# A change to a kernel

A Trainium2 kernel in raw Bass. Each change is traced through the code before it is run; then its result is given, and at the end why.

## The inputs

From the reference program:

~~~python
kernel_name = 'mk_gnn_ffn_d1_gnn_r8_0d0028'
~~~

The reference program's inputs, by name, type and shape:

~~~text
x: float32 [1250, 512]
src: int32 [20000]
dst: int32 [20000]
L0_gnn_W_l: float32 [512, 512]
L0_gnn_b_l: float32 [512]
L0_gnn_W_r: float32 [512, 512]
L0_gnn_gamma: float32 [512]
L0_gnn_beta: float32 [512]
L0_ffn_gate_w: float32 [4, 512]
L0_ffn_gate_b: float32 [4]
L0_ffn_ln1_w: float32 [4, 512]
L0_ffn_ln1_b: float32 [4, 512]
L0_ffn_in_proj_w: float32 [4, 1536, 512]
L0_ffn_in_proj_b: float32 [4, 1536]
L0_ffn_out_proj_w: float32 [4, 512, 512]
L0_ffn_out_proj_b: float32 [4, 512]
L0_ffn_ln2_w: float32 [4, 512]
L0_ffn_ln2_b: float32 [4, 512]
L0_ffn_mlp_w1: float32 [4, 256, 512]
L0_ffn_mlp_b1: float32 [4, 256]
L0_ffn_mlp_w2: float32 [4, 512, 256]
L0_ffn_mlp_b2: float32 [4, 512]
~~~

## The kernel

This version passes the check below. Parts that the changes do not touch are left out, as marked.

~~~python
from contextlib import ExitStack
import concourse.bass as bass
from concourse import mybir
F32 = mybir.dt.float32
F16 = mybir.dt.float16
I32 = mybir.dt.int32
ALU = mybir.AluOpType
ACT = mybir.ActivationFunctionType
AX = mybir.AxisListType
N = 1250
D = 512
P = 128
TT = 125
NT = N // TT
NB = 5
BW = N // NB
KC = D // P
E_EDGES = 20000
NCH = E_EDGES // TT
G = 8
NG = NCH // G
GS = 5
GH = G // 2
EPS = 1e-5
NE = 4
LB = 256
LW = NB * LB
DS = D + 2
BIG = 32768.0
LIST = 1536
H = 8
HD = D // H
HID = 256
NTL = LW // P
W_QKV = 0
W_OUT = KC * 3 * D
W_1 = W_OUT + KC * D
W_2 = W_1 + KC * HID
WCOLS = W_2 + HID // P * D
WP = 1024
WB = 5
NWP = WCOLS // WP
QKV_P, OUT_P, W1_P = (W_OUT - W_QKV) // WP, W_1 // WP, W_2 // WP
L1W, L1B, BQ, BK, BV, L2W, L2B, B1 = 0, 4, 8, 12, 16, 20, 24, 28
NPAR = 30
MARK = HD
SHIFT = 96
NPB = 4
FAR = -30000.0
class Tally:
    def __init__(self, engine, name, start=0):
        self.engine = engine
        self.reg = engine.alloc_register(name)
        engine.reg_mov(self.reg, start)
        self.off = 0
    def at(self, k):
        return self.engine.snap(self.reg) + (self.off + k)
    def skip(self, n):
        self.off += n
    def settle(self):
        if self.off:
            self.engine.reg_add(self.reg, self.reg, self.off)
        self.off = 0
def spans_of(nb):
    return [(c0, min(512, nb * LB - c0)) for c0 in range(0, nb * LB, 512)]
def scores_beside(nx, i):
    first = nx // 6 if nx > 4 else nx // 4
    return [k for k in (2 * (i - first), 2 * (i - first) + 1) if 0 <= k < nx]
def row_beside(nx):
    return min(nx - 1, nx // 6 + nx // 2 + 3)
def settle(self):
        if self.off:
            self.engine.reg_add(self.reg, self.reg, self.off)
        self.off = 0
def settle(tallies):
    for t in tallies:
        t.settle()
def program(nc, x, src, dst, gnn_w, gnn_par, gate_w, gate_b, ew, epar_d, erow, out):
    stack = ExitStack()
    with stack:
        def sem(name):
            return stack.enter_context(nc.semaphore(name))
        def sb(name, shape, dt, where=None):
            return (where or stack).enter_context(nc.sbuf_tensor(name, shape, dt))
        def dram(name, shape, dt):
            return nc.dram_tensor(name, shape, dt, kind="Internal").ap()
        marks_dram = dram("marks_dram", (NE, 2, 2, LW), F16)
        es = dram("es", (NE * LIST, D), F32)
        x2_dram = dram("x2_dram", (N, D), F32)
        lists = dram("lists", (NE * LIST, DS), F32)
        ident = sb("ident", [P, P], F32)
        nblocks = sb("nblocks", [1, NE], I32)
        slots = sb("slots", [TT, NT, 2], I32)
        probs = sb("probs", [TT, NT, 2], F32)
        x2_mem = sb("x2_mem", [P, NTL * DS], F32)
        x2 = x2_mem[0:TT, 0:NT * D].rearrange("p (t d) -> p t d", t=NT)
        w_raw = x2_mem[:, 0:2 * KC * D]
        banks = [stack.enter_context(nc.psum_tensor(f"bank{i}", [P, 512], F32)) for i in range(8)]
# ... lines 99 to 112 left out
        iota = sb("iota", [TT, N], F16, gnn)
# ... lines 114 to 145 left out
        q_hi = sb("q_hi", [P, 2, LW], F16)
        k_hi = sb("k_hi", [P, 2, LW], F16)
        v_head = sb("v_head", [P, 2, NTL, P], F32)
        zero_row = sb("zero_row", [P, D], F32)
        l2half = sb("l2half", [P, NTL], F32)
        route = ExitStack()
        rows = sb("rows", [TT, NT, DS], F32, route)
# ... lines 153 to 166 left out
        gap = sb("gap", [TT, 4, NT], F32, route)
        tri = sb("tri", [TT, TT], F16, route)
        ones_r = sb("ones_r", [TT, P], F16, route)
        before = sb("before", [TT, 2, NE, NT], F32, route)
        tile_sum = sb("tile_sum", [P, 2, NE, NT], F32, route)
        tile_base = sb("tile_base", [P, 2, NE, NT + 1], F32, route)
# ... lines 173 to 193 left out
        v_stat = x2_mem[:, :].rearrange("p (t d) -> p t d", t=NTL)
        v_rows = v_stat[:, :, 0:D]
        probs_t = sb("probs_t", [P, NPB, 512], F32)
        oT = [sb(f"oT{i}", [P, H // 2, LW], F16) for i in range(2)]
        n2 = sb("n2", [P, 2, D], F32)
        t32 = sb("t32", [P, 2, 512], F32)
        halves = sb("halves", [P, 2, 2, LW], F16)
        row_par = sb("row_par", [P, 2, D], F32)
        den = sb("den", [P, LW], F32)
        o_pair = sb("o_pair", [P, LW], F32)
        mx = sb("mx", [P, 2, NTL, 3], F32)
        neg_max = sb("neg_max", [P, 2, NTL], F16)
        l2st = sb("l2st", [P, NTL, 6], F32)
        l2mv = sb("l2mv", [P, NTL, 2], F32)
        l2r = sb("l2r", [P, NTL], F32)
        pp, sbk, stb, pvb = banks[0:2], banks[2:4], banks[4:6], banks[6:8]
        s_x = [sem(f"s_xin{t}") for t in range(NT)]
        s_edges = sem("s_edges")
        s_gw = sem("s_gw")
# ... lines 213 to 254 left out
        s_x2out = sem("s_x2out")
# ... lines 256 to 260 left out
        s_idle = sem("s_idle")
# ... lines 262 to 266 left out
        s_rp = sem("s_rp")
        s_nr = [sem(f"s_nr{b}") for b in range(NB)]
        s_xr = sem("s_xr")
        s_es = [sem(f"s_es{b}") for b in range(NB)]
        s_esz = sem("s_esz")
        s_stored = sem("s_stored")
        s_econst = sem("s_econst")
        s_pp = sem("s_pp")
        s_taken = sem("s_taken")
# ... lines 276 to 287 left out
        s_xb = sem("s_xb")
        s_l2v = sem("s_l2v")
        s_l2r = sem("s_l2r")
        s_n1 = sem("s_n1")
        s_n2 = sem("s_n2")
        s_fin = sem("s_fin")
        s_g = [sem(f"s_g{i}") for i in range(2)]
        s_xy = [sem(f"s_xy{i}") for i in range(2)]
        s_y = sem("s_y")
        s_yout = [sem(f"s_yout{i}") for i in range(2)]
        s_gate = sem("s_gate")
        s_rmv = sem("s_rmv")
        s_rr = sem("s_rr")
# ... lines 301 to 317 left out
        s_logit = sem("s_logit")
        w_r = w_raw.rearrange("p (m c n) -> p m c n", m=2, c=KC)
        x_t = x.rearrange("(t p) d -> p t d", p=TT)
        x2d_t = x2_dram.rearrange("(t p) d -> p t d", p=TT)
        b_at = [banks[6], banks[7]]
        ab = [banks[0:3], banks[3:6]]
        A_COLS = [(0, 512), (512, 512), (1024, N - 1024)]
        AT_COLS = [(0, 4), (4, 4), (8, 2)]
        block = stack.enter_context(nc.Block())
        @block.sync
        def _(sp):
            def load_piece(e, p):
                if isinstance(e, int):
                    if p >= WB:
                        sp.wait_ge(s_elo, p - WB + 1)
                    rows_of_e = ew[e:e + 1, :, :]
                else:
                    rows_of_e = ew[bass.ds(nc.s_assert_within(e, 0, NE - 1), 1), :, :]
                    sp.wait_ge(s_elo, e * NWP + (p - WB + 1))
                sp.dma_start(w_stage[:, p % WB, :], rows_of_e[:, :, p * WP:(p + 1) * WP].rearrange(
                    "a p n -> (a p) n")).then_inc(s_wst[p % WB], 16)
# ... lines 339 to 347 left out
                sp.dma_start(x_again[:, t % 2, :], x_t[:, t, :]).then_inc(s_xagain[t % 2], 16)
            for t in range(NT):
                sp.wait_ge(s_x2, t + 1)
                sp.dma_start(x2d_t[:, t, :], x2[:, t, :]).then_inc(s_x2out, 16)
            sp.dma_start(gate[:, :], gate_w.partition_broadcast(TT)).then_inc(s_gate, 16)
            sp.dma_start(gate_bias[:, :], gate_b.partition_broadcast(TT)).then_inc(s_gate, 16)
            for p in range(QKV_P):
                load_piece(0, p)
            sp.wait_ge(s_marks, 1)
            sp.dma_start(marks_dram, marks[:, :, :, :]).then_inc(s_marksout, 16)
            sp.wait_ge(s_x2out, 16 * NT)
            sp.wait_ge(s_marksout, 16)
            sp.wait_ge(s_scat, 16 * (2 * NT + 2 * NE))
            sp.sem_inc(s_routed, 1)
            taken = Tally(sp, "sp_taken", 2)
            stored = [Tally(sp, f"sp_stored{b}", 16) for b in range(NB)]
            for b in range(NB):
                sp.sem_inc(s_es[b], 16)
            sp.dma_start(epar[:, :, :], epar_d).then_inc(s_epar, 16)
            sp.wait_ge(s_nblocks, 1)
            sp.wait_ge(s_econst, 9)
            def expert_sp(e, nb):
                for b in range(nb):
                    list_rows = lists[bass.ds(e * LIST + b * LB, LB), :].rearrange("(t p) d -> p t d", p=P)
                    sp.wait_ge(s_es[b], stored[b].at(0))
                    sp.sem_inc(s_idle, 1)
                    sp.dma_start(v_stat[:, 2 * b:2 * b + 2, :],
                                 list_rows).then_inc(s_nr[b], 16)
                for side, m in enumerate((q_hi, k_hi)):
                    for hd in range(2):
                        sp.dma_start(m[MARK:MARK + 2, hd, :], marks_dram[bass.ds(e, 1), side, :, :].rearrange(
                            "a r n -> (a r) n")).then_inc(s_mk, 16)
                sp.dma_start(row_par[:, :, :], erow[bass.ds(e, 1), :, :].partition_broadcast(P)).then_inc(s_rp, 16)
                for p in range(QKV_P, NWP):
                    load_piece(e, p)
                with sp.If(e < NE - 1):
                    for p in range(WB):
                        load_piece(e + 1, p)
                sp.dma_start(es[bass.ds(e * LIST + nb * LB, LIST - nb * LB), :].rearrange("(i p) d -> p i d", p=P),
                             zero_row[:, :].unsqueeze(1).broadcast_to([P, (LIST - nb * LB) // P, D])
                             ).then_inc(s_esz, 16)
                list_rows = lists[bass.ds(e * LIST, nb * LB), 0:D].rearrange("(t p) d -> p t d", p=P)
                sp.wait_ge(s_vh, e * H + H)
                sp.sem_inc(s_idle, 1)
                sp.dma_start(v_rows[:, 0:2 * nb, :], list_rows).then_inc(s_xr, 16)
                with sp.If(e < NE - 1):
                    for p in range(WB, QKV_P):
                        load_piece(e + 1, p)
                nt, ns = 2 * nb, len(spans_of(nb))
                taken.skip(4 * nt + 2 * H * ns + 2 * ns)
                for b in range(nb):
                    es_rows = es[bass.ds(e * LIST + b * LB, LB), :].rearrange("(t p) d -> p t d", p=P)
                    sp.wait_ge(s_taken, taken.at(2 * b + 2))
                    sp.sem_inc(s_idle, 1)
                    sp.dma_start(es_rows, v_rows[:, 2 * b:2 * b + 2, :]).then_inc(s_es[b], 16)
                    stored[b].skip(16)
                taken.skip(nt)
                for r in [taken] + stored:
                    r.settle()
            with sp.Fori(0, NE) as e:
                sp.wait_ge(s_fin, e + 1)
                nb_e = sp.value_load(nblocks[0:1, bass.ds(e, 1)], min_val=1, max_val=NB)
                for nb in range(1, NB + 1):
                    with sp.If(nb_e == nb):
                        expert_sp(e, nb)
            for b in range(NB):
                sp.wait_ge(s_es[b], stored[b].at(0))
                sp.sem_inc(s_idle, 1)
            sp.wait_ge(s_esz, 16 * NE)
            sp.sem_inc(s_stored, 1)
            def x2_again(t):
                sp.dma_start(t32[0:TT, t % 2, :], x2d_t[:, t, :]).then_inc(s_xy[t % 2], 16)
            x2_again(0)
            x2_again(1)
            for t in range(NT):
                sp.wait_ge(s_y, t + 1)
                sp.dma_start(out.rearrange("(t p) d -> p t d", p=TT)[:, t, :], n2[0:TT, t % 2, :]
                             ).then_inc(s_yout[t % 2], 16)
                if t + 2 < NT:
                    x2_again(t + 2)
            for i in range(2):
                sp.wait_ge(s_yout[i], 16 * (NT // 2))
        @block.gpsimd
        def _(pool):
            def low_weights(e, p):
                cols = slice(p * WP, (p + 1) * WP)
                pool.wait_ge(s_ehi, e * NWP + (p + 1))
                nc.gpsimd.tensor_tensor(w16[:, 1, cols], w_stage[:, p % WB, :], w16[:, 0, cols],
                                        ALU.subtract).then_inc(s_elo, 1)
            nc.gpsimd.memset(ident[:, :], 0.0).then_inc(s_pch, 1)
            nc.gpsimd.memset(half[:, :], -0.5).then_inc(s_pch, 1)
# ... lines 439 to 486 left out
            nc.gpsimd.iota(list0[:, :, :], pattern=[[LIST, NE], [0, NT]], base=0, channel_multiplier=0,
                           allow_small_or_imprecise_dtypes=True).then_inc(s_tri, 1)
            nc.gpsimd.iota(pad_iota[:, :, :], pattern=[[LIST, NE], [P, 2]], base=0, channel_multiplier=1,
                           allow_small_or_imprecise_dtypes=True).then_inc(s_tri, 1)
            nc.gpsimd.iota(pos[:, :], pattern=[[1, LW]], base=0, channel_multiplier=0,
                           allow_small_or_imprecise_dtypes=True).then_inc(s_tri, 1)
            pool.wait_ge(s_rpch, 2)
            nc.gpsimd.affine_select(out=tri[:, :], in_=tri[:, :], compare_op=ALU.is_gt, fill=0.0,
                                    base=0, pattern=[[1, TT]], channel_multiplier=-1).then_inc(s_tri, 1)
            pool.wait_ge(s_rmv, 1)
            nc.gpsimd.tensor_tensor(rrstd[:, :], rmv[:, :, 1], minus_half[:, :], ALU.pow).then_inc(s_rr, 1)
            nc.gpsimd.memset(zeros[:, :], 0.0).then_inc(s_zero, 1)
            pool.wait_ge(s_rmv, 2)
            nc.gpsimd.tensor_tensor(rows[:, :, D + 1], rmv[:, :, 1], minus_half[:, :], ALU.pow).then_inc(s_rr, 1)
            for p in range(QKV_P):
                low_weights(0, p)
            nc.gpsimd.tensor_copy(ident_h[:, :], ident[:, :]).then_inc(s_econst, 1)
            nc.gpsimd.memset(q_hi[:, :, :], 0.0).then_inc(s_econst, 1)
            nc.gpsimd.memset(k_hi[:, :, :], 0.0).then_inc(s_econst, 1)
            nc.gpsimd.memset(v_head[:, :, :, :], 1.0).then_inc(s_econst, 1)
            nc.gpsimd.memset(l2half[:, :], -0.5).then_inc(s_econst, 1)
            nc.gpsimd.memset(zero_row[:, :], 0.0).then_inc(s_econst, 1)
            pool.wait_ge(s_econst, 6)
            nc.gpsimd.memset(k_hi[SHIFT:SHIFT + 1, :, :], 1.0).then_inc(s_econst, 3)
            pool.wait_ge(s_econst, 9)
            pool.wait_ge(s_slots, 1)
            pool.wait_ge(s_rn, 1)
            pool.wait_ge(s_rr, 2)
            for t in range(NT):
                for k in range(2):
                    nc.gpsimd.indirect_dma_start(
                        out=lists, out_offset=bass.IndirectOffsetOnAxis(ap=slots[:, t, k:k + 1], axis=0),
                        in_=rows[:, t, :], in_offset=None, bounds_check=NE * LIST - 1,
                        oob_is_err=False).then_inc(s_scat, 16)
            pool.wait_ge(s_zero, 1)
            pool.wait_ge(s_pads, 1)
            for e in range(NE):
                for i in range(2):
                    nc.gpsimd.indirect_dma_start(
                        out=lists, out_offset=bass.IndirectOffsetOnAxis(ap=pad_row[:, e, i:i + 1], axis=0),
                        in_=zeros[:, :], in_offset=None, bounds_check=NE * LIST - 1,
                        oob_is_err=False).then_inc(s_scat, 16)
            pool.wait_ge(s_routed, 1)
            taken = Tally(pool, "pool_taken", 2)
            summed = Tally(pool, "pool_summed", 4)
            normed = Tally(pool, "pool_normed", 0)
            def expert_pool(e, nb):
                spans, nt = spans_of(nb), 2 * nb
                ns = len(spans)
                taken.skip(2 * nt)
                pool.wait_ge(s_taken, taken.at(0))
                taken.settle()
                def copy_values(j, hd):
                    nc.gpsimd.tensor_copy(v_head[:, hd, 0:nt, hd * HD:(hd + 1) * HD],
                                          v_rows[:, 0:nt, bass.ds(j * P + hd * HD, HD)]).then_inc(s_vh, 1)
                def after_head():
                    summed.skip(ns * nt)
                    pool.wait_ge(s_pv, summed.at(0))
                    pool.sem_inc(s_idle, 1)
                for hd in range(2):
                    nc.gpsimd.tensor_copy(v_head[:, hd, 0:nt, hd * HD:(hd + 1) * HD], v_rows[:, 0:nt, hd * HD:(hd + 1) * HD]
                                          ).then_inc(s_vh, 1)
                for p in range(QKV_P, NWP):
                    low_weights(e, p)
                summed.settle()
                with nc.gpsimd.Fori(0, H // 2 - 1) as j:
                    after_head()
                    copy_values(j + 1, 0)
                    after_head()
                    copy_values(j + 1, 1)
                    summed.settle()
                summed.skip(2 * ns * nt)
                pool.wait_ge(s_xr, e * 16 + 16)
                pool.wait_ge(s_rp, e * 16 + 16)
                for t in range(nt):
                    nc.gpsimd.tensor_tensor(v_rows[:, t, :], v_rows[:, t, :], row_par[:, 0, :],
                                            ALU.add).then_inc(s_xb, 1)
                with nc.gpsimd.If(e < NE - 1):
                    for p in range(QKV_P // 2):
                        low_weights(e + 1, p)
                pool.wait_ge(s_l2v, e + 1)
                nc.gpsimd.tensor_tensor(l2r[:, 0:nt], l2mv[:, 0:nt, 1], l2half[:, 0:nt], ALU.pow).then_inc(s_l2r, 1)
                with nc.gpsimd.If(e < NE - 1):
                    for p in range(QKV_P // 2, QKV_P):
                        low_weights(e + 1, p)
                for t in range(nt):
                    pool.wait_ge(s_n2, normed.at(t + 1))
                    nc.gpsimd.tensor_tensor(v_rows[:, t, :], v_rows[:, t, :], row_par[:, 1, :],
                                            ALU.add).then_inc(s_xb, 1)
                normed.skip(nt)
                taken.skip(8 * ns * 2 + 3 * nt + 2 * ns)
                for r in (taken, normed, summed):
                    r.settle()
            with nc.gpsimd.Fori(0, NE) as e:
                nb_e = nc.gpsimd.value_load(nblocks[0:1, bass.ds(e, 1)], min_val=1, max_val=NB)
                for nb in range(1, NB + 1):
                    with nc.gpsimd.If(nb_e == nb):
                        expert_pool(e, nb)
            pool.wait_ge(s_stored, 1)
            for t in range(NT):
                if t >= 2:
                    pool.wait_ge(s_y, t - 1)
                for k in range(2):
                    nc.gpsimd.indirect_dma_start(
                        out=probs_t[0:TT, 2 * (t % 2) + k, :], out_offset=None, in_=es,
                        in_offset=bass.IndirectOffsetOnAxis(ap=slots[:, t, k:k + 1], axis=0),
                        bounds_check=NE * LIST - 1, oob_is_err=False).then_inc(s_g[t % 2], 16)
        @block.scalar
        def _(act):
            def high_weights(e, p):
                act.wait_ge(s_wst[p % WB], e * (16 * NWP // WB) + 16 * (p // WB + 1))
                nc.scalar.copy(w16[:, 0, p * WP:(p + 1) * WP], w_stage[:, p % WB, :]).then_inc(s_ehi, 1)
# ... lines 599 to 611 left out
            def copy_rows(t, u):
                act.wait_ge(s_arow, t + 1)
                for k, (c0, cn) in enumerate(A_COLS):
                    last = nc.scalar.copy(a_row[:, u, c0:c0 + cn], ab[u][k][0:TT, 0:cn])
                last.then_inc(s_acopy, 1)
# ... lines 617 to 702 left out
                def copy_maxima(hd):
                    for s, (c0, cn) in enumerate(spans):
                        act.wait_ge(s_pp, filled.at(s + 1))
                        nc.scalar.copy(q_hi[SHIFT:SHIFT + 1, hd, c0:c0 + cn],
                                       pp[(hd * ns + s) % 2][0:1, 0:cn]).then_inc(s_taken, 1)
                    filled.skip(ns)
# ... lines 709 to 772 left out
        def _(pe):
# ... lines 774 to 888 left out
            PASSES = [(0, 0), (1, 0), (0, 1)]
            def product(bank, lhs, rhs, chunks):
                for n, (a, b) in enumerate(PASSES):
                    for c in range(chunks):
                        last = nc.tensor.matmul(bank, lhs(a, c), rhs(b, c), start=(n == 0 and c == 0),
                                                stop=(n == 2 and c == chunks - 1))
                return last
            def turn(rows_of, t):
                for c in range(KC):
                    last = nc.tensor.transpose(pp[t % 2][:, c * P:(c + 1) * P], rows_of[:, c * P:(c + 1) * P],
                                               ident[:, :])
                last.then_inc(s_pp, 1)
# ... lines 901 to 1057 left out
        def _(dve):
            chain = [0]
            def link(ins):
                chain[0] += 1
                ins.then_inc(s_dch, 1)
                dve.wait_ge(s_dch, chain[0])
# ... lines 1064 to 1157 left out
            for t in range(NT):
# ... lines 1159 to 1162 left out
                nc.vector.tensor_tensor(x2[:, t, :], banks[2 + t % 2][0:TT, :], x_again[:, t % 2, :],
                                        ALU.add).then_inc(s_x2, 1)
            def row_stats(src_rows, stage):
                for t in range(NT):
                    last = nc.vector.bn_stats(rst6[:, t, :], src_rows(t)).then_inc(s_rst, 1)
                for t in range(NT):
                    dve.wait_ge(s_rst, stage * NT + t + 1)
                    last = nc.vector.bn_aggr(rmv[:, t, :], rst6[:, t, :])
                link(last)
                nc.vector.tensor_scalar(rmv[:, :, 1], rmv[:, :, 1], EPS, None, ALU.add).then_inc(s_rmv, 1)
                dve.wait_ge(s_rr, stage + 1)
            dve.wait_ge(s_x2, NT)
            row_stats(lambda t: x2[:, t, :], 0)
            for t in range(NT):
                nc.vector.tensor_scalar(rows[:, t, 0:D], x2[:, t, :], rmv[:, t, 0:1], rrstd[:, t:t + 1],
                                        ALU.subtract, ALU.mult).then_inc(s_xf, 1)
            dve.wait_ge(s_xf, NT)
            row_stats(lambda t: rows[:, t, 0:D], 1)
            nc.vector.tensor_copy(rows[:, :, D], rmv[:, :, 0]).then_inc(s_rn, 1)
            dve.wait_ge(s_gate, 32)
            for t in range(NT):
# ... lines 1184 to 1214 left out
            link(last)
            nc.vector.tensor_tensor(gap[:, 0, :], best[:, 1, :], best[:, 0, :], ALU.subtract).then_inc(s_gap, 1)
            dve.wait_ge(s_ex, 1)
            link(nc.vector.tensor_scalar(gap[:, 2, :], gap[:, 1, :], 1.0, None, ALU.add))
            link(nc.vector.reciprocal(gap[:, 3, :], gap[:, 2, :]))
            nc.vector.tensor_copy(probs[:, :, 0], gap[:, 3, :])
            nc.vector.tensor_tensor(probs[:, :, 1], gap[:, 1, :], gap[:, 3, :], ALU.mult)
            dve.wait_ge(s_pref, 1)
            dve.wait_ge(s_tot, 1)
            nc.vector.tensor_copy(before[:, :, :, :].rearrange("p k e t -> p (k e t)"),
# ... lines 1225 to 1241 left out
            link(last)
            nc.vector.tensor_copy(slots[:, :, :].rearrange("p t k -> p k t"), slot_f[:, :, :]).then_inc(s_slots, 1)
            link(nc.vector.tensor_tensor(total[:, :], tile_base[:, 0, :, NT], tile_base[:, 1, :, NT], ALU.add))
            link(nc.vector.tensor_tensor(pad_f[:, :, :], pad_iota[:, :, :],
                                         total[:, :].unsqueeze(2).broadcast_to([P, NE, 2]), ALU.add))
            nc.vector.tensor_copy(pad_row[:, :, :], pad_f[:, :, :]).then_inc(s_pads, 1)
            link(nc.vector.memset(blocks_f[:, 0, :], 1.0))
            for b in range(1, NB):
                link(nc.vector.tensor_scalar(blocks_f[:, 1, :], total[0:1, :], float(b * LB), None, ALU.is_gt))
                link(nc.vector.tensor_tensor(blocks_f[:, 0, :], blocks_f[:, 0, :], blocks_f[:, 1, :], ALU.add))
            nc.vector.tensor_copy(nblocks[:, :], blocks_f[:, 0, :]).then_inc(s_nblocks, 1)
            dve.wait_ge(s_rr, 2)
            nc.vector.tensor_tensor(own[:, 0, :], tile_base[0:NE, 0, :, NT], ident[0:NE, 0:NE], ALU.mult)
            link(nc.vector.tensor_tensor(own[:, 1, :], total[0:NE, :], ident[0:NE, 0:NE], ALU.mult))
            link(nc.vector.tensor_reduce(bound[:, :], own[:, :, :], AX.X, ALU.add))
# ... lines 1257 to 1260 left out
            nc.vector.tensor_scalar(marks[:, 1, :, :], in_grp[:, :, :], BIG, -BIG, ALU.mult,
                                    ALU.add).then_inc(s_marks, 1)
            dve.wait_ge(s_nblocks, 1)
            dve.wait_ge(s_routed, 1)
            dve.wait_ge(s_epar, 16)
            dve.wait_ge(s_econst, 9)
            dve.sem_inc(s_split, 2)
            dve.sem_inc(s_mx, 2)
            dve.sem_inc(s_oT, 1)
            dve.sem_inc(s_fin, 1)
            filled = Tally(dve, "dve_ppfilled", 0)
            taken = Tally(dve, "dve_taken", 2)
            seconds = Tally(dve, "dve_seconds", 0)
            steps = Tally(dve, "dve_steps", 0)
# ... lines 1275 to 1281 left out
            def step(ins):
                ins.then_inc(s_ech, 1)
                steps.skip(1)
                dve.wait_ge(s_ech, steps.at(0))
            def split_columns(t, count_at):
                dve.wait_ge(s_taken, taken.at(count_at))
                cols = slice(t * P, (t + 1) * P)
                src_t = t32[:, t % 2, :].rearrange("p (c n) -> p c n", c=KC)
                step(nc.vector.tensor_copy(hT[0][:, :, cols], src_t))
                nc.vector.tensor_tensor(hT[1][:, :, cols], src_t, hT[0][:, :, cols],
                                        ALU.subtract).then_inc(s_split, 1)
            def expert_dve(e, nb):
                spans, nt = spans_of(nb), 2 * nb
                ns = len(spans)
                nx = ns * nt
                for t in range(nt + 2):
                    if t < nt:
                        if t % 2 == 0:
                            dve.wait_ge(s_nr[t // 2], loaded[t // 2].at(16))
                            loaded[t // 2].skip(16)
                        nc.vector.tensor_scalar(v_rows[:, t, :], v_rows[:, t, :], v_stat[:, t, D:D + 1],
                                                v_stat[:, t, D + 1:D + 2], ALU.subtract, ALU.mult).then_inc(s_n1, 1)
                    if t >= 2:
                        split_columns(t - 2, t - 1)
                splits.skip(nt)
                taken.skip(2 * nt)
                filled.skip(2 * nt)
                for r in counts:
# ... lines 1310 to 1375 left out
                def finish(j):
                    divide(j, ns - 1)
                    on.skip(2 * ns)
                    heads.skip(ns)
# ... lines 1380 to 1409 left out
                filled.skip(2 * H * ns)
                seconds.skip(1)
                dve.wait_ge(s_oT, heads.at(0))
                for t in range(nt):
                    dve.wait_ge(s_xb, biased.at(t + 1))
                    dve.wait_ge(s_pp, filled.at(t + 1))
                    nc.vector.tensor_tensor(v_rows[:, t, :], pp[t % 2][:, :], v_rows[:, t, :],
                                            ALU.add).then_inc(s_taken, 1)
                    if t > 0:
                        dve.wait_ge(s_taken, taken.at(t))
                        nc.vector.bn_stats(l2st[:, t - 1, :], v_rows[:, t - 1, :])
                dve.wait_ge(s_taken, taken.at(nt))
                step(nc.vector.bn_stats(l2st[:, nt - 1, :], v_rows[:, nt - 1, :]))
                dve.sem_inc(s_idle, 1)
# ... lines 1424 to 1441 left out
                for k in range(2 * ns):
                    hc, (c0, cn) = k // ns, spans[k % ns]
                    dve.wait_ge(s_taken, taken.at(k + 1))
                    step(nc.vector.tensor_copy(hid[0][:, hc, c0:c0 + cn], t32[:, k % 2, 0:cn]))
                    nc.vector.tensor_tensor(hid[1][:, hc, c0:c0 + cn], t32[:, k % 2, 0:cn],
                                            hid[0][:, hc, c0:c0 + cn], ALU.subtract).then_inc(s_split, 1)
                taken.skip(2 * ns)
                filled.skip(2 * ns)
                for t in range(nt):
                    dve.wait_ge(s_xb, biased.at(t + 1))
                    dve.wait_ge(s_pp, filled.at(t + 1))
                    last = nc.vector.tensor_tensor(v_rows[:, t, :], pp[t % 2][:, :], v_rows[:, t, :],
                                                   ALU.add).then_inc(s_taken, 1)
                biased.skip(nt)
                taken.skip(nt)
                filled.skip(nt)
                dve.wait_ge(s_taken, taken.at(0))
                dve.sem_inc(s_fin, 1)
                splits.skip(nt + 2 * ns)
                for r in counts:
                    r.settle()
            splits = Tally(dve, "dve_splits", 2)
            loaded = [Tally(dve, f"dve_loaded{b}", 0) for b in range(NB)]
            counts += [splits] + loaded
            with nc.vector.Fori(0, NE) as e:
                nb_e = nc.vector.value_load(nblocks[0:1, bass.ds(e, 1)], min_val=1, max_val=NB)
                step(nc.vector.tensor_copy(ep[:, :].unsqueeze(1), epar[:, bass.ds(e, 1), :]))
                nc.vector.tensor_scalar(ep[:, BQ:BK], ep[:, BQ:BK], HD ** -0.5, None, ALU.mult).then_inc(s_ep, 1)
                steps.settle()
                for nb in range(1, NB + 1):
                    with nc.vector.If(nb_e == nb):
                        expert_dve(e, nb)
            for t in range(NT):
                dve.wait_ge(s_xy[t % 2], 16 * (t // 2 + 1))
                dve.wait_ge(s_g[t % 2], 32 * (t // 2 + 1))
                if t >= 2:
                    dve.wait_ge(s_yout[t % 2], 16 * (t // 2))
                y = n2[0:TT, t % 2, :]
                step(nc.vector.scalar_tensor_tensor(y, probs_t[0:TT, 2 * (t % 2), :], probs[:, t, 0:1],
                                                    t32[0:TT, t % 2, :], ALU.mult, ALU.add))
                nc.vector.scalar_tensor_tensor(y, probs_t[0:TT, 2 * (t % 2) + 1, :], probs[:, t, 1:2], y,
                                               ALU.mult, ALU.add).then_inc(s_y, 1)
_INS = ['x', 'src', 'dst', 'gnn_w', 'gnn_par', 'gate_w', 'gate_b', 'ew', 'epar', 'erow']
_OUTS = [((N, D), 'float32')]
def kernel(**inputs):
    import numpy as _np
    import concourse.bacc as _bacc
    from concourse import mybir as _mybir
    from concourse.bass_utils import run_bass_kernel_spmd as _run
    def chunked(v):
        return v.reshape(-1, P).T
    def by_chunk(w):
        w = w.transpose(0, 2, 1)
        return w.reshape(NE, -1, P, w.shape[2]).transpose(0, 2, 1, 3).reshape(NE, P, -1)
    a = {k: _np.asarray(v) for k, v in inputs.items()}
    lay = {
        'x': a['x'],
        'src': a['src'].reshape(NCH, TT).T,
        'dst': a['dst'].reshape(NCH, TT).T,
        'gnn_w': _np.concatenate([a[k].T.reshape(KC, P, D).transpose(1, 0, 2).reshape(P, KC * D)
                                  for k in ('L0_gnn_W_l', 'L0_gnn_W_r')], 1),
        'gnn_par': _np.stack([chunked(a[k]) for k in ('L0_gnn_b_l', 'L0_gnn_gamma', 'L0_gnn_beta')], 1),
        'gate_w': a['L0_ffn_gate_w'],
        'gate_b': a['L0_ffn_gate_b'].reshape(1, NE),
        'ew': _np.concatenate([by_chunk(a['L0_ffn_' + k]) for k in ('in_proj_w', 'out_proj_w', 'mlp_w1', 'mlp_w2')], 2),
        'epar': _np.concatenate([a['L0_ffn_' + k].reshape(NE, -1, P).transpose(2, 0, 1) for k in (
            'ln1_w', 'ln1_b', 'in_proj_b', 'ln2_w', 'ln2_b', 'mlp_b1')], 2),
        'erow': _np.stack([a['L0_ffn_out_proj_b'], a['L0_ffn_mlp_b2']], 1),
    }
    nc = _bacc.Bacc("TRN2", target_bir_lowering=False, num_devices=1)
    arrays, args = {}, []
    for name in _INS:
        v = _np.ascontiguousarray(lay[name])
        arrays[f"in_{name}_dram"] = v
        args.append(nc.dram_tensor(f"in_{name}_dram", v.shape, _mybir.dt.from_np(v.dtype), kind="ExternalInput").ap())
    for i, (shape, dtype) in enumerate(_OUTS):
        dt = _mybir.dt.from_np(_np.dtype(dtype))
        args.append(nc.dram_tensor(f"out_{i}_dram", shape, dt, kind="ExternalOutput").ap())
    program(nc, *args)
    r = _run(nc, [arrays], core_ids=[0])
    return r.results[0]["out_0_dram"]
~~~

## The check

Each version is built for the chip and then run in the instruction-level simulator with its race detector on. The run must end, and the outputs must be finite and agree with the reference within bounds. A version can fail by a data race, a semaphore race, a deadlock, NaN or inf, wrong values, a read of memory that it has not written, or a refusal by the build. The simulator fills memory that was never written with NaN and refuses most reads of bytes that still belong to an earlier tile.

## Change 1, to the kernel above

~~~diff
--- before.py
+++ after.py
@@ -25,7 +25,8 @@
 NE = 4
 LB = 256
 LW = NB * LB
-DS = D + 2
+DS = D + 5
+NOT_A_ROW = 4096.0
 BIG = 32768.0
 LIST = 1536
 H = 8
@@ -85,13 +86,11 @@
         def dram(name, shape, dt):
             return nc.dram_tensor(name, shape, dt, kind="Internal").ap()
         marks_dram = dram("marks_dram", (NE, 2, 2, LW), F16)
-        es = dram("es", (NE * LIST, D), F32)
-        x2_dram = dram("x2_dram", (N, D), F32)
         lists = dram("lists", (NE * LIST, DS), F32)
         ident = sb("ident", [P, P], F32)
         nblocks = sb("nblocks", [1, NE], I32)
         slots = sb("slots", [TT, NT, 2], I32)
-        probs = sb("probs", [TT, NT, 2], F32)
+        first_n = sb("first_n", [P, NE], F32)
         x2_mem = sb("x2_mem", [P, NTL * DS], F32)
         x2 = x2_mem[0:TT, 0:NT * D].rearrange("p (t d) -> p t d", t=NT)
         w_raw = x2_mem[:, 0:2 * KC * D]
@@ -146,7 +145,6 @@
         q_hi = sb("q_hi", [P, 2, LW], F16)
         k_hi = sb("k_hi", [P, 2, LW], F16)
         v_head = sb("v_head", [P, 2, NTL, P], F32)
-        zero_row = sb("zero_row", [P, D], F32)
         l2half = sb("l2half", [P, NTL], F32)
         route = ExitStack()
         rows = sb("rows", [TT, NT, DS], F32, route)
@@ -197,15 +195,21 @@
         oT = [sb(f"oT{i}", [P, H // 2, LW], F16) for i in range(2)]
         n2 = sb("n2", [P, 2, D], F32)
         t32 = sb("t32", [P, 2, 512], F32)
-        halves = sb("halves", [P, 2, 2, LW], F16)
         row_par = sb("row_par", [P, 2, D], F32)
-        den = sb("den", [P, LW], F32)
-        o_pair = sb("o_pair", [P, LW], F32)
         mx = sb("mx", [P, 2, NTL, 3], F32)
         neg_max = sb("neg_max", [P, 2, NTL], F16)
         l2st = sb("l2st", [P, NTL, 6], F32)
         l2mv = sb("l2mv", [P, NTL, 2], F32)
         l2r = sb("l2r", [P, NTL], F32)
+        place = sb("place", [P, NTL], F32)
+        share = sb("share", [P, 3, NTL], F32)
+        token = sb("token", [P, NTL], I32)
+        attention = ExitStack()
+        halves = sb("halves", [P, 2, 2, LW], F16, attention)
+        den = sb("den", [P, LW], F32, attention)
+        o_pair = sb("o_pair", [P, LW], F32, attention)
+        attention.close()
+        total_rows = sb("total_rows", [P, NTL, D], F32)
         pp, sbk, stb, pvb = banks[0:2], banks[2:4], banks[4:6], banks[6:8]
         s_x = [sem(f"s_xin{t}") for t in range(NT)]
         s_edges = sem("s_edges")
@@ -267,9 +271,13 @@
         s_rp = sem("s_rp")
         s_nr = [sem(f"s_nr{b}") for b in range(NB)]
         s_xr = sem("s_xr")
-        s_es = [sem(f"s_es{b}") for b in range(NB)]
-        s_esz = sem("s_esz")
-        s_stored = sem("s_stored")
+        s_probs = sem("s_probs")
+        s_first = sem("s_first")
+        s_attended = sem("s_attended")
+        s_token = sem("s_token")
+        s_share = sem("s_share")
+        s_run = sem("s_run")
+        s_back_out = sem("s_back_out")
         s_econst = sem("s_econst")
         s_pp = sem("s_pp")
         s_taken = sem("s_taken")
@@ -291,10 +299,7 @@
         s_n1 = sem("s_n1")
         s_n2 = sem("s_n2")
         s_fin = sem("s_fin")
-        s_g = [sem(f"s_g{i}") for i in range(2)]
-        s_xy = [sem(f"s_xy{i}") for i in range(2)]
         s_y = sem("s_y")
-        s_yout = [sem(f"s_yout{i}") for i in range(2)]
         s_gate = sem("s_gate")
         s_rmv = sem("s_rmv")
         s_rr = sem("s_rr")
@@ -318,7 +323,7 @@
         s_logit = sem("s_logit")
         w_r = w_raw.rearrange("p (m c n) -> p m c n", m=2, c=KC)
         x_t = x.rearrange("(t p) d -> p t d", p=TT)
-        x2d_t = x2_dram.rearrange("(t p) d -> p t d", p=TT)
+        out_t = out.rearrange("(t p) d -> p t d", p=TT)
         b_at = [banks[6], banks[7]]
         ab = [banks[0:3], banks[3:6]]
         A_COLS = [(0, 512), (512, 512), (1024, N - 1024)]
@@ -348,7 +353,7 @@
                 sp.dma_start(x_again[:, t % 2, :], x_t[:, t, :]).then_inc(s_xagain[t % 2], 16)
             for t in range(NT):
                 sp.wait_ge(s_x2, t + 1)
-                sp.dma_start(x2d_t[:, t, :], x2[:, t, :]).then_inc(s_x2out, 16)
+                sp.dma_start(out_t[:, t, :], x2[:, t, :]).then_inc(s_x2out, 16)
             sp.dma_start(gate[:, :], gate_w.partition_broadcast(TT)).then_inc(s_gate, 16)
             sp.dma_start(gate_bias[:, :], gate_b.partition_broadcast(TT)).then_inc(s_gate, 16)
             for p in range(QKV_P):
@@ -359,18 +364,12 @@
             sp.wait_ge(s_marksout, 16)
             sp.wait_ge(s_scat, 16 * (2 * NT + 2 * NE))
             sp.sem_inc(s_routed, 1)
-            taken = Tally(sp, "sp_taken", 2)
-            stored = [Tally(sp, f"sp_stored{b}", 16) for b in range(NB)]
-            for b in range(NB):
-                sp.sem_inc(s_es[b], 16)
             sp.dma_start(epar[:, :, :], epar_d).then_inc(s_epar, 16)
             sp.wait_ge(s_nblocks, 1)
             sp.wait_ge(s_econst, 9)
             def expert_sp(e, nb):
                 for b in range(nb):
                     list_rows = lists[bass.ds(e * LIST + b * LB, LB), :].rearrange("(t p) d -> p t d", p=P)
-                    sp.wait_ge(s_es[b], stored[b].at(0))
-                    sp.sem_inc(s_idle, 1)
                     sp.dma_start(v_stat[:, 2 * b:2 * b + 2, :],
                                  list_rows).then_inc(s_nr[b], 16)
                 for side, m in enumerate((q_hi, k_hi)):
@@ -383,9 +382,6 @@
                 with sp.If(e < NE - 1):
                     for p in range(WB):
                         load_piece(e + 1, p)
-                sp.dma_start(es[bass.ds(e * LIST + nb * LB, LIST - nb * LB), :].rearrange("(i p) d -> p i d", p=P),
-                             zero_row[:, :].unsqueeze(1).broadcast_to([P, (LIST - nb * LB) // P, D])
-                             ).then_inc(s_esz, 16)
                 list_rows = lists[bass.ds(e * LIST, nb * LB), 0:D].rearrange("(t p) d -> p t d", p=P)
                 sp.wait_ge(s_vh, e * H + H)
                 sp.sem_inc(s_idle, 1)
@@ -393,40 +389,12 @@
                 with sp.If(e < NE - 1):
                     for p in range(WB, QKV_P):
                         load_piece(e + 1, p)
-                nt, ns = 2 * nb, len(spans_of(nb))
-                taken.skip(4 * nt + 2 * H * ns + 2 * ns)
-                for b in range(nb):
-                    es_rows = es[bass.ds(e * LIST + b * LB, LB), :].rearrange("(t p) d -> p t d", p=P)
-                    sp.wait_ge(s_taken, taken.at(2 * b + 2))
-                    sp.sem_inc(s_idle, 1)
-                    sp.dma_start(es_rows, v_rows[:, 2 * b:2 * b + 2, :]).then_inc(s_es[b], 16)
-                    stored[b].skip(16)
-                taken.skip(nt)
-                for r in [taken] + stored:
-                    r.settle()
             with sp.Fori(0, NE) as e:
                 sp.wait_ge(s_fin, e + 1)
                 nb_e = sp.value_load(nblocks[0:1, bass.ds(e, 1)], min_val=1, max_val=NB)
                 for nb in range(1, NB + 1):
                     with sp.If(nb_e == nb):
                         expert_sp(e, nb)
-            for b in range(NB):
-                sp.wait_ge(s_es[b], stored[b].at(0))
-                sp.sem_inc(s_idle, 1)
-            sp.wait_ge(s_esz, 16 * NE)
-            sp.sem_inc(s_stored, 1)
-            def x2_again(t):
-                sp.dma_start(t32[0:TT, t % 2, :], x2d_t[:, t, :]).then_inc(s_xy[t % 2], 16)
-            x2_again(0)
-            x2_again(1)
-            for t in range(NT):
-                sp.wait_ge(s_y, t + 1)
-                sp.dma_start(out.rearrange("(t p) d -> p t d", p=TT)[:, t, :], n2[0:TT, t % 2, :]
-                             ).then_inc(s_yout[t % 2], 16)
-                if t + 2 < NT:
-                    x2_again(t + 2)
-            for i in range(2):
-                sp.wait_ge(s_yout[i], 16 * (NT // 2))
         @block.gpsimd
         def _(pool):
             def low_weights(e, p):
@@ -496,6 +464,8 @@
             pool.wait_ge(s_rmv, 1)
             nc.gpsimd.tensor_tensor(rrstd[:, :], rmv[:, :, 1], minus_half[:, :], ALU.pow).then_inc(s_rr, 1)
             nc.gpsimd.memset(zeros[:, :], 0.0).then_inc(s_zero, 1)
+            nc.gpsimd.iota(rows[:, :, D + 4], pattern=[[TT, NT]], base=-int(NOT_A_ROW), channel_multiplier=1,
+                           allow_small_or_imprecise_dtypes=True).then_inc(s_rr, 1)
             pool.wait_ge(s_rmv, 2)
             nc.gpsimd.tensor_tensor(rows[:, :, D + 1], rmv[:, :, 1], minus_half[:, :], ALU.pow).then_inc(s_rr, 1)
             for p in range(QKV_P):
@@ -505,13 +475,15 @@
             nc.gpsimd.memset(k_hi[:, :, :], 0.0).then_inc(s_econst, 1)
             nc.gpsimd.memset(v_head[:, :, :, :], 1.0).then_inc(s_econst, 1)
             nc.gpsimd.memset(l2half[:, :], -0.5).then_inc(s_econst, 1)
-            nc.gpsimd.memset(zero_row[:, :], 0.0).then_inc(s_econst, 1)
+            nc.gpsimd.iota(place[:, :], pattern=[[P, NTL]], base=0, channel_multiplier=1,
+                           allow_small_or_imprecise_dtypes=True).then_inc(s_econst, 1)
             pool.wait_ge(s_econst, 6)
             nc.gpsimd.memset(k_hi[SHIFT:SHIFT + 1, :, :], 1.0).then_inc(s_econst, 3)
             pool.wait_ge(s_econst, 9)
             pool.wait_ge(s_slots, 1)
             pool.wait_ge(s_rn, 1)
-            pool.wait_ge(s_rr, 2)
+            pool.wait_ge(s_rr, 3)
+            pool.wait_ge(s_probs, 2)
             for t in range(NT):
                 for k in range(2):
                     nc.gpsimd.indirect_dma_start(
@@ -530,6 +502,9 @@
             taken = Tally(pool, "pool_taken", 2)
             summed = Tally(pool, "pool_summed", 4)
             normed = Tally(pool, "pool_normed", 0)
+            gathered = Tally(pool, "pool_gathered", 0)
+            added = Tally(pool, "pool_added", 0)
+            pool.wait_ge(s_x2out, 16 * NT)
             def expert_pool(e, nb):
                 spans, nt = spans_of(nb), 2 * nb
                 ns = len(spans)
@@ -561,6 +536,13 @@
                 for t in range(nt):
                     nc.gpsimd.tensor_tensor(v_rows[:, t, :], v_rows[:, t, :], row_par[:, 0, :],
                                             ALU.add).then_inc(s_xb, 1)
+                pool.wait_ge(s_attended, e + 1)
+                pool.wait_ge(s_token, e + 1)
+                for t in range(nt):
+                    nc.gpsimd.indirect_dma_start(
+                        out=total_rows[:, t, :], out_offset=None, in_=out,
+                        in_offset=bass.IndirectOffsetOnAxis(ap=token[:, t:t + 1], axis=0),
+                        bounds_check=N - 1, oob_is_err=False).then_inc(s_run, 16)
                 with nc.gpsimd.If(e < NE - 1):
                     for p in range(QKV_P // 2):
                         low_weights(e + 1, p)
@@ -575,22 +557,22 @@
                                             ALU.add).then_inc(s_xb, 1)
                 normed.skip(nt)
                 taken.skip(8 * ns * 2 + 3 * nt + 2 * ns)
-                for r in (taken, normed, summed):
+                for t in range(nt):
+                    pool.wait_ge(s_y, added.at(t + 1))
+                    nc.gpsimd.indirect_dma_start(
+                        out=out, out_offset=bass.IndirectOffsetOnAxis(ap=token[:, t:t + 1], axis=0),
+                        in_=total_rows[:, t, :], in_offset=None, bounds_check=N - 1,
+                        oob_is_err=False).then_inc(s_back_out, 16)
+                added.skip(nt)
+                gathered.skip(16 * nt)
+                pool.wait_ge(s_back_out, gathered.at(0))
+                for r in (taken, normed, summed, added, gathered):
                     r.settle()
             with nc.gpsimd.Fori(0, NE) as e:
                 nb_e = nc.gpsimd.value_load(nblocks[0:1, bass.ds(e, 1)], min_val=1, max_val=NB)
                 for nb in range(1, NB + 1):
                     with nc.gpsimd.If(nb_e == nb):
                         expert_pool(e, nb)
-            pool.wait_ge(s_stored, 1)
-            for t in range(NT):
-                if t >= 2:
-                    pool.wait_ge(s_y, t - 1)
-                for k in range(2):
-                    nc.gpsimd.indirect_dma_start(
-                        out=probs_t[0:TT, 2 * (t % 2) + k, :], out_offset=None, in_=es,
-                        in_offset=bass.IndirectOffsetOnAxis(ap=slots[:, t, k:k + 1], axis=0),
-                        bounds_check=NE * LIST - 1, oob_is_err=False).then_inc(s_g[t % 2], 16)
         @block.scalar
         def _(act):
             def high_weights(e, p):
@@ -1170,7 +1152,7 @@
                     last = nc.vector.bn_aggr(rmv[:, t, :], rst6[:, t, :])
                 link(last)
                 nc.vector.tensor_scalar(rmv[:, :, 1], rmv[:, :, 1], EPS, None, ALU.add).then_inc(s_rmv, 1)
-                dve.wait_ge(s_rr, stage + 1)
+                dve.wait_ge(s_rr, stage * 2 + 1)
             dve.wait_ge(s_x2, NT)
             row_stats(lambda t: x2[:, t, :], 0)
             for t in range(NT):
@@ -1217,8 +1199,8 @@
             dve.wait_ge(s_ex, 1)
             link(nc.vector.tensor_scalar(gap[:, 2, :], gap[:, 1, :], 1.0, None, ALU.add))
             link(nc.vector.reciprocal(gap[:, 3, :], gap[:, 2, :]))
-            nc.vector.tensor_copy(probs[:, :, 0], gap[:, 3, :])
-            nc.vector.tensor_tensor(probs[:, :, 1], gap[:, 1, :], gap[:, 3, :], ALU.mult)
+            nc.vector.tensor_copy(rows[:, :, D + 2], gap[:, 3, :]).then_inc(s_probs, 1)
+            nc.vector.tensor_tensor(rows[:, :, D + 3], gap[:, 1, :], gap[:, 3, :], ALU.mult).then_inc(s_probs, 1)
             dve.wait_ge(s_pref, 1)
             dve.wait_ge(s_tot, 1)
             nc.vector.tensor_copy(before[:, :, :, :].rearrange("p k e t -> p (k e t)"),
@@ -1245,12 +1227,13 @@
             link(nc.vector.tensor_tensor(pad_f[:, :, :], pad_iota[:, :, :],
                                          total[:, :].unsqueeze(2).broadcast_to([P, NE, 2]), ALU.add))
             nc.vector.tensor_copy(pad_row[:, :, :], pad_f[:, :, :]).then_inc(s_pads, 1)
+            nc.vector.tensor_copy(first_n[:, :], tile_base[:, 0, :, NT]).then_inc(s_first, 1)
             link(nc.vector.memset(blocks_f[:, 0, :], 1.0))
             for b in range(1, NB):
                 link(nc.vector.tensor_scalar(blocks_f[:, 1, :], total[0:1, :], float(b * LB), None, ALU.is_gt))
                 link(nc.vector.tensor_tensor(blocks_f[:, 0, :], blocks_f[:, 0, :], blocks_f[:, 1, :], ALU.add))
             nc.vector.tensor_copy(nblocks[:, :], blocks_f[:, 0, :]).then_inc(s_nblocks, 1)
-            dve.wait_ge(s_rr, 2)
+            dve.wait_ge(s_rr, 3)
             nc.vector.tensor_tensor(own[:, 0, :], tile_base[0:NE, 0, :, NT], ident[0:NE, 0:NE], ALU.mult)
             link(nc.vector.tensor_tensor(own[:, 1, :], total[0:NE, :], ident[0:NE, 0:NE], ALU.mult))
             link(nc.vector.tensor_reduce(bound[:, :], own[:, :, :], AX.X, ALU.add))
@@ -1290,6 +1273,15 @@
                 step(nc.vector.tensor_copy(hT[0][:, :, cols], src_t))
                 nc.vector.tensor_tensor(hT[1][:, :, cols], src_t, hT[0][:, :, cols],
                                         ALU.subtract).then_inc(s_split, 1)
+            def owners(e, nt):
+                w0, w1, mix = share[:, 0, 0:nt], share[:, 1, 0:nt], share[:, 2, 0:nt]
+                nc.vector.tensor_scalar(token[:, 0:nt], v_stat[:, 0:nt, D + 4], NOT_A_ROW, None,
+                                        ALU.add).then_inc(s_token, 1)
+                nc.vector.tensor_copy(w0, v_stat[:, 0:nt, D + 2])
+                nc.vector.tensor_tensor(w1, v_stat[:, 0:nt, D + 3], v_stat[:, 0:nt, D + 2], ALU.subtract)
+                step(nc.vector.tensor_scalar(mix, place[:, 0:nt], first_n[:, bass.ds(e, 1)], None, ALU.is_ge))
+                step(nc.vector.tensor_tensor(mix, mix, w1, ALU.mult))
+                nc.vector.tensor_tensor(mix, mix, w0, ALU.add).then_inc(s_share, 1)
             def expert_dve(e, nb):
                 spans, nt = spans_of(nb), 2 * nb
                 ns = len(spans)
@@ -1303,6 +1295,7 @@
                                                 v_stat[:, t, D + 1:D + 2], ALU.subtract, ALU.mult).then_inc(s_n1, 1)
                     if t >= 2:
                         split_columns(t - 2, t - 1)
+                owners(e, nt)
                 splits.skip(nt)
                 taken.skip(2 * nt)
                 filled.skip(2 * nt)
@@ -1410,6 +1403,7 @@
                 filled.skip(2 * H * ns)
                 seconds.skip(1)
                 dve.wait_ge(s_oT, heads.at(0))
+                dve.sem_inc(s_attended, 1)
                 for t in range(nt):
                     dve.wait_ge(s_xb, biased.at(t + 1))
                     dve.wait_ge(s_pp, filled.at(t + 1))
@@ -1447,22 +1441,35 @@
                                             hid[0][:, hc, c0:c0 + cn], ALU.subtract).then_inc(s_split, 1)
                 taken.skip(2 * ns)
                 filled.skip(2 * ns)
-                for t in range(nt):
-                    dve.wait_ge(s_xb, biased.at(t + 1))
-                    dve.wait_ge(s_pp, filled.at(t + 1))
-                    last = nc.vector.tensor_tensor(v_rows[:, t, :], pp[t % 2][:, :], v_rows[:, t, :],
-                                                   ALU.add).then_inc(s_taken, 1)
+                dve.wait_ge(s_share, e + 1)
+                dve.wait_ge(s_run, fetched.at(16 * nt))
+                dve.sem_inc(s_idle, 1)
+                for t in range(nt + 1):
+                    if t < nt:
+                        dve.wait_ge(s_xb, biased.at(t + 1))
+                        dve.wait_ge(s_pp, filled.at(t + 1))
+                        nc.vector.tensor_tensor(v_rows[:, t, :], pp[t % 2][:, :], v_rows[:, t, :],
+                                                ALU.add).then_inc(s_taken, 1)
+                    if t > 0:
+                        dve.wait_ge(s_taken, taken.at(t))
+                        nc.vector.scalar_tensor_tensor(total_rows[:, t - 1, :], v_rows[:, t - 1, :],
+                                                       share[:, 2, t - 1:t], total_rows[:, t - 1, :],
+                                                       ALU.mult, ALU.add).then_inc(s_y, 1)
                 biased.skip(nt)
                 taken.skip(nt)
                 filled.skip(nt)
-                dve.wait_ge(s_taken, taken.at(0))
+                fetched.skip(16 * nt)
+                results.skip(nt)
+                dve.wait_ge(s_y, results.at(0))
                 dve.sem_inc(s_fin, 1)
                 splits.skip(nt + 2 * ns)
                 for r in counts:
                     r.settle()
             splits = Tally(dve, "dve_splits", 2)
             loaded = [Tally(dve, f"dve_loaded{b}", 0) for b in range(NB)]
-            counts += [splits] + loaded
+            fetched = Tally(dve, "dve_fetched", 0)
+            results = Tally(dve, "dve_results", 0)
+            counts += [splits, fetched, results] + loaded
             with nc.vector.Fori(0, NE) as e:
                 nb_e = nc.vector.value_load(nblocks[0:1, bass.ds(e, 1)], min_val=1, max_val=NB)
                 step(nc.vector.tensor_copy(ep[:, :].unsqueeze(1), epar[:, bass.ds(e, 1), :]))
@@ -1471,16 +1478,6 @@
                 for nb in range(1, NB + 1):
                     with nc.vector.If(nb_e == nb):
                         expert_dve(e, nb)
-            for t in range(NT):
-                dve.wait_ge(s_xy[t % 2], 16 * (t // 2 + 1))
-                dve.wait_ge(s_g[t % 2], 32 * (t // 2 + 1))
-                if t >= 2:
-                    dve.wait_ge(s_yout[t % 2], 16 * (t // 2))
-                y = n2[0:TT, t % 2, :]
-                step(nc.vector.scalar_tensor_tensor(y, probs_t[0:TT, 2 * (t % 2), :], probs[:, t, 0:1],
-                                                    t32[0:TT, t % 2, :], ALU.mult, ALU.add))
-                nc.vector.scalar_tensor_tensor(y, probs_t[0:TT, 2 * (t % 2) + 1, :], probs[:, t, 1:2], y,
-                                               ALU.mult, ALU.add).then_inc(s_y, 1)
 _INS = ['x', 'src', 'dst', 'gnn_w', 'gnn_par', 'gate_w', 'gate_b', 'ew', 'epar', 'erow']
 _OUTS = [((N, D), 'float32')]
 def kernel(**inputs):
~~~

### Trace

1. The diff in order.
- `DS` grows to D+5 = 517; `NOT_A_ROW` = 4096. This widens `lists`, `x2_mem`, `rows`, `v_stat`.
- `es`, `x2_dram`, `probs`, `zero_row` go; `first_n` [P, NE] is added.
- `place`, `share`, `token` are added; `halves`, `den`, `o_pair` move into a closed `attention` stack; `total_rows` [P, NTL, D] is allocated after it.
- Semaphores: `s_es`, `s_esz`, `s_stored`, `s_g`, `s_xy`, `s_yout` go; `s_probs`, `s_first`, `s_attended`, `s_token`, `s_share`, `s_run`, `s_back_out` come.
- SP stores `x2` into `out`; its `s_es` waits, `es` stores and final loop go.
- Pool: iota into `rows[:, :, D + 4]` increments `s_rr`; iota into `place` replaces the `zero_row` memset; waits become `s_rr` 3 and `s_probs` 2; per expert, a gather from `out` and a scatter back.
- DVE: `row_stats` waits on `stage * 2 + 1`; probabilities go into `rows`; copy into `first_n`; new `owners`; `s_attended`; the last loop adds into `total_rows`; the final loop goes.

2. `s_rr`. Pool increments it three times: the `rrstd` pow, the new iota, the pow into `rows[:, :, D + 1]`. Stage 1 waits for 3, as do pool and the later DVE wait: all three producers, so these close. Stage 0 waits for 1 and then reads `rrstd[:, t:t + 1]`. Between `nc.gpsimd.tensor_tensor(rrstd...).then_inc(s_rr, 1)` and `nc.gpsimd.iota(rows[:, :, D + 4]...).then_inc(s_rr, 1)` stands only the `zeros` memset, and no wait. Before the change the second increment lay behind `pool.wait_ge(s_rmv, 2)`, which DVE reaches only after its wait for 1. Can the iota's increment meet the wait for 1? The Trainium skill, "PSUM — Partial Sum Buffer", calls the GpSimd queue strict FIFO. "GPSIMD Engine Reference" states that each core starts the next instruction when it finishes its own share, and that completion needs all eight cores; it warns that consecutive instructions are no barrier between cores. Each core passes through the pow before the iota, so the iota cannot complete on all cores before each has run its share of the pow. Whether the writes drain in that order, the Trainium skill does not say. This stays a lesser suspicion.

3. `s_econst`: six increments of 1 as before (the iota takes the memset's place), then 3; total 9. `place` is read by DVE after `dve.wait_ge(s_econst, 9)`. Closed by that line.

4. Columns of `rows` before the scatter: D under `s_rn`, D+1 and D+4 under `s_rr` 3, D+2 and D+3 under `s_probs` 2. All 517 columns have a writer. The shape of `zeros` is in left-out lines. D+4 holds p + 125·t − 4096; adding 4096 gives tokens 0..1249. Pad rows of zeros give 4096, above `bounds_check=N - 1`, so they are dropped; their `total_rows` bytes hold leftover attention data and never reach `out`. Whether DVE's read of those leftover bytes is refused cannot be fixed from the printed lines.

5. `first_n`. The writer is `nc.vector.tensor_copy(first_n[:, :], tile_base[:, 0, :, NT]).then_inc(s_first, 1)`. No printed line waits on `s_first`. The reader in `owners` is on DVE as well. The next line, `link(nc.vector.memset(blocks_f...))`, waits on a later DVE instruction's completion, and many more links and steps follow before `owners`. The risk is small: many waited-on DVE instructions stand between.

6. Inside `owners`, with nt = 2·nb columns:
- a: `token` written, increments `s_token`.
- b: `tensor_copy(w0, ...)`, no increment.
- c: `tensor_tensor(w1, ...)`, no increment.
- d: `step(tensor_scalar(mix, place, first_n, is_ge))`, waited.
- e: `step(tensor_tensor(mix, mix, w1, mult))` reads `w1` and `mix`.
- f: adds `w0`, increments `s_share`.
Is c to e ordered? The Trainium skill, "VectorE: DVE Perf Modes", states that a same-engine read after write is unsafe without a semaphore or one intervening DVE op. Here d intervenes and is waited on; b likewise has c, d and e behind it. Closed by the `step` at d. The reads of columns D+2..D+4 follow `dve.wait_ge(s_nr[t // 2], ...)` for every block. Value: place ≥ first_n selects D+3, else D+2; mix = w0 + flag·(w1), which is p1 or p0 up to rounding. The ordering of first-choice rows before second-choice rows is set in left-out lines.

7. Reuse of `token` and `v_stat` between experts. DVE ends expert e with `dve.wait_ge(s_y, results.at(0))`, `dve.sem_inc(s_fin, 1)`. SP's reload of `v_stat` waits on `s_fin` ≥ e+2, after all DVE reads of `v_rows`; the scatter reads `total_rows`, not `v_rows`, so dropping the `s_es` wait is sound. But the scatter of expert e reads `token[:, t:t + 1]` as offsets, issued after `pool.wait_ge(s_y, added.at(t + 1))`, and only pool waits on `s_back_out`. Does anything hold back DVE's write of `token` for e+1? DVE waits on `s_nr` (SP loads, gated by `s_fin` only), then `split_columns` waits on `s_taken`, whose increments come from ACT after PE turns rows normalised by DVE. The weights for e+1's QKV come from `low_weights(e + 1, p)`, issued by pool before the scatter. With e = 0, nb = 3: `s_y` reaches 6, `s_fin` reaches 2, pool issues its sixth scatter, SP loads three blocks, DVE runs t = 0..7 and then `owners(1, 6)` overwrites `token[:, 0:6]`. Pool's first act in expert 1, `copy_values`-style copies after `s_back_out`, is not on this path: it itself waits on `s_taken` `taken.at(0)` after 2·nt, produced in the same phase. No printed wait links `s_back_out` to DVE's write. The write of `token` and the scatter's read are unordered.

8. `total_rows` overlays `halves`, `den`, `o_pair`: each is 5120 bytes (2·2·1280·2 = 10240 for `halves`, 5120 each for the others), 20480 in all, equal to 10·512·4 = 20480. The gather waits `s_attended` ≥ e+1, after `s_oT`. In the other direction, expert e+1's attention writes `halves` while the scatter of e may still read `total_rows`. Writes that follow a `s_vh` increment are ordered through pool's `s_back_out` wait; the first `halves` write in `split_pair` is left out, so this second race is possible but not shown.

9. `out` in DRAM. The first gather follows `pool.wait_ge(s_x2out, 16 * NT)`; later gathers follow `s_back_out` at its full count. `s_run` is awaited at 16·nt, the full count, and the next gathers sit behind `s_attended`. Tokens within one expert are distinct. The last wait on `s_back_out` covers the output. Closed.

10. Counts: `s_y` gains nt per expert on DVE; `added` and `results` skip nt; `taken` skips are unchanged. No wait is unsatisfiable. Space changes are small: +120 bytes in `x2_mem`, +200 for the new tiles, −2048 for `zero_row`.

11. Weighing. The `token` overwrite against the scatter's offset read has no ordering on any schedule from expert 1 on, and the overlay of step 8 may add a second race. The `s_rr` wait of step 2 comes earlier in the run but is only possible. The forecast is a data race.

Verdict before the run: it fails with a data race (chance of passing: 14 in 100).

### Result

The version failed with a data race.

~~~text
RaceCondition: Single-core race (core 0)
WRITE(token) without proper synchronization with prior op READ(token) that updates s_back_out to 16, but this WRITE only waited on s_back_out >= 0.
Prior Instruction I-1602 :  PL DMACopy out=[dt.float32@out_0_dram_set:[[512, 1250], [1, 512]]] in=[dt.float32@total_rows_set:[[5120, 128], [1, 512]], dt.int32@token_set:[[10, 128], [1, 1]], R[Pool_val_1249_1600]] queue=qPoolDynamic mode=Copy oob_is_err=False cce_op=AluOpType.bypass single_packet=False ant_dge_precooked=False  update:S[s_back_out]+=16
Current Instruction I-21739 : DVE TensorScalarPtr out=[dt.int32@token_set:[[10, 128], [1, 4]]] in=[dt.float32@x2_mem_set+516:[[5170, 128], [517, 4]], 4096] op0=AluOpType.add reverse0=False op1=AluOpType.bypass reverse1=False apply_transpose=False is_tensor_scalar_addr=False is_scalar_tensor_tensor=False is_tensor_tensor_scan=False negate_second_output=False  update:S[s_token]++1
~~~

## Trying a fix

Step 7 found it: DVE I-21739 writes `token` (four columns) in `owners`, having waited only for `s_back_out` 0, while Pool's scatter I-1602 reads its offsets and updates that count to 16. DVE needs the full count; before `s_fin`, the wait also covers step 8's overlay.

~~~diff
--- before.py
+++ after.py
@@ -1462,4 +1462,5 @@
                 results.skip(nt)
                 dve.wait_ge(s_y, results.at(0))
+                dve.wait_ge(s_back_out, fetched.at(0))
                 dve.sem_inc(s_fin, 1)
                 splits.skip(nt + 2 * ns)
~~~

After its skip, `fetched.at(0)` is 16 times all tiles so far, exactly what the scatters add to `s_back_out`. Those scatters need only `s_y` counts that DVE has already given, so no cycle arises, and the next expert's scatters come after this wait. The next `token` write and, likely, the left-out `halves` writes now follow it. No space is added. The remaining risks are a fault the first race hid in a later expert and leftover bytes in padded `total_rows`. Chance of passing: 82 in 100.

The patched version passed the check.

The pass confirms that the full count before `s_fin` closes the reported race; it was not run on a chip. It adds more order than the `token` write needs: SP's next list loads and DVE's next normalising no longer overlap the scatters. The forecast's "need only `s_y` counts" is too narrow: Pool's earlier waits count too, passed before the `s_xb` counts that DVE awaited. For `halves`, the try guessed at left-out lines; no run tested them alone.

## Why change 1 failed

The rule, from the message: a write must be ordered after the completion of an earlier read of the same bytes, here an indirect DMA's read of its offsets. Before the change, the printed indirect DMAs took their offsets from `slots` and `pad_row`, written once before the expert loop.

The Trainium skill ("Trainium Architecture — The Big Picture") says engines synchronise only through semaphores, so a chip has the same gap. A late scatter would send rows to the next expert's token indices. How often the timing allows this was not run.

The trace in hindsight. Step 7 decided it, with the right pair; its nb = 3 was illustrative, while the reported write has nt = 4. In step 8 the phrase "each is 5120 bytes" is false (`halves` is 10240, as the step's own parenthesis says); "10·512·4 = 20480" is right. Step 10's "+200 for the new tiles" is 216: 40 + 120 + 40 + 16 for `first_n`; it also omits `rows`, +120, and the removed `probs`, −80. Steps 4 and 8 rested on left-out lines.

The patched version leaves the `s_rr` lines of step 2, the unwaited `s_first` and the pad rows as they were, and passed, so none of them failed the check. In step 2, the iota's increment comes after the one that stage 0 counts, from the same engine in order, and such an increment is safe for that wait. For step 8's overlay, the wait on `s_back_out` precedes `s_fin` and DVE's work on the next expert, so DVE's writes there follow the scatters; whether it raced before is not shown.

To carry over. When a change adds a DMA inside a loop and another engine rewrites, on each trip, bytes that it reads (its source or, for an indirect DMA, its offset tile), check that the writing engine waits, directly or through a relay semaphore, on that DMA's full completion count. A wait that only the issuing engine makes, with nothing passed on to the writer, does not order the writer.
